# A change to a kernel

A Trainium2 kernel in raw Bass. Each change is traced through the code before it is run; then its result is given, and at the end why.

## The inputs

From the reference program:

~~~python
kernel_name = 'mk_metaformer_d2_conv_nhwc128_3f5a04'
~~~

The reference program's inputs, by name, type and shape:

~~~text
x: float32 [32, 56, 56, 128]
L0_conv_rpb_table: float32 [169, 4]
L0_conv_w_qkv: float32 [384, 128]
L0_conv_w_proj: float32 [128, 128]
L0_conv_b_proj: float32 [128]
L0_ffn_router_w: float32 [128, 8]
L0_ffn_router_b: float32 [8]
L0_ffn_expert_w: float32 [8, 128, 128]
L0_ffn_expert_b: float32 [8, 128]
L1_conv_Wf: float32 [128, 260]
L1_conv_bf: float32 [260]
L1_conv_k0: float32 [3, 3, 1, 128]
L1_conv_k1: float32 [5, 5, 1, 128]
L1_conv_k2: float32 [7, 7, 1, 128]
L1_conv_Wh: float32 [128, 128]
L1_conv_bh: float32 [128]
L1_conv_gamma: float32 [128]
L1_conv_beta: float32 [128]
L1_conv_Wp: float32 [128, 128]
L1_conv_bp: float32 [128]
L1_ffn_W: float32 [128, 128]
L1_ffn_V: float32 [128, 128]
L1_ffn_gamma: float32 [128]
L1_ffn_beta: float32 [128]
~~~

## The kernel

This version passes the check below. Parts that the changes do not touch are left out, as marked.

~~~python
from contextlib import ExitStack
import concourse.bass as bass
from concourse import mybir
F32 = mybir.dt.float32
ALU = mybir.AluOpType
ACT = mybir.ActivationFunctionType
AX = mybir.AxisListType
P = 128
C = 128
IMG = 56
PIX = IMG * IMG
WS = 7
SHIFT = 3
WTOK = WS * WS
HEADS = 4
# ... lines 16 to 18 left out
BANK = 512
MANY = 1 << 20
class Step:
    def __init__(self, loop, unroll, off):
        self.loop, self.unroll, self.off = loop, unroll, off
        self.is_static = isinstance(loop, int)
    def __add__(self, k):
        return Step(self.loop, self.unroll, self.off + k)
    def __sub__(self, k):
        return self + -k
    def val(self, scale=1, plus=0):
        return self.loop * (self.unroll * scale) + (self.off * scale + plus)
    def slot(self, n):
        assert self.unroll % n == 0
        return self.off % n
    def turn(self, n, scale=1, plus=0):
        return self.loop * (self.unroll // n * scale) + (self.off // n * scale + plus)
# ... lines 36 to 48 left out
def hold(eng, sem, value, ticks):
    eng.wait_ge(sem, value)
    eng.sem_inc(ticks, 1)
# ... lines 52 to 54 left out
    def sb(self, name, shape):
        return self.ctx.enter_context(self.nc.sbuf_tensor(f"{self.name}_{name}", shape, F32))
    def ps(self, name, shape):
        return self.ctx.enter_context(self.nc.psum_tensor(f"{self.name}_{name}", shape, F32))
    def sem(self, name):
        self.used.append(self.ctx.enter_context(self.nc.semaphore(f"{self.name}_{name}")))
        return self.used[-1]
# ... lines 62 to 76 left out
def attention_stage(nc, B, x_win, w_qkv_t, w_proj_t, b_proj, rpb_rev, shift_mask, ident, x1):
# ... lines 78 to 82 left out
    S = Stage(nc, "att")
    with S.ctx:
# ... lines 85 to 114 left out
        ticks = S.sem("ticks")
# ... lines 116 to 147 left out
        def _(sp):
# ... lines 149 to 151 left out
            SIDE = 2 * WS - 1
            for h in range(HEADS):
                for r1 in range(WS):
                    off = h * SIDE * SIDE + (WS - 1 - r1) * SIDE + WS - 1
                    sp.dma_start(dram(rel_dram, (h * WTOK + r1 * WS) * WTOK, [(WS, WS), (WTOK, WS), (1, WS)]),
                                 dram(rpb_rev, off, [(SIDE, WS), (-1, WS), (1, WS)])).then_inc(rel_spread, 16)
# ... lines 158 to 162 left out
            def load(n):
                s = n.slot(8)
                for odd in range(2):
                    src = dram(x_win, n.val(W * WTOK * C, odd * WTOK * C),
                               [(C, WTOK), (2 * WTOK * C, PAIRS), (1, C)])
                    sp.dma_start(xin[odd * 64:odd * 64 + WTOK, s, :, :], src).then_inc(x_in[s], 16)
            def step(n, first, last):
# ... lines 170 to 177 left out
                for odd in range(2):
                    for part in range(2):
                        at = part * IMG * 28 * C + n.off % 8 * WTOK * 4 * C + odd * C
                        sp.dma_start(dram(x1, Step(n.loop, 1, n.off // 8).val(PIX * C, at),
                                          [(4 * C, WTOK), (2 * C, 2), (1, C)]),
                                     x1s[odd * 64:odd * 64 + WTOK, n.slot(4), 2 * part:2 * part + 2, :])\
# ... lines 184 to 189 left out
        def _(pool):
# ... lines 191 to 197 left out
            def norm(n):
                a, s = n.slot(4), n.slot(8)
                hold(pool, stats, n.val(1, 1), ticks)
                pool.tensor_scalar(rstd[:, a, :], mv[:, a, :, 1], EPS, None, ALU.add).then_inc(eps_added, 1)
                pool.wait_ge(eps_added, n.val(1, 1))
                pool.tensor_tensor(rstd[:, a, :], rstd[:, a, :], halfneg[:], ALU.pow).then_inc(rstd_done, 1)
                pool.wait_ge(rstd_done, n.val(1, 1))
                pool.sem_inc(ticks, 1)
                for t in range(PAIRS):
                    ins = pool.tensor_scalar(xn[:, a, t, :], xin[:, s, t, :], mv[:, a, t, 0:1],
                                             rstd[:, a, t:t + 1], ALU.subtract, ALU.mult)
                ins.then_inc(normed, 1)
                pool.wait_ge(normed, n.val(1, 1))
                pool.tensor_tensor(xin[:, s, :, :], xin[:, s, :, :],
                                   bproj[:].unsqueeze(1).to_broadcast([P, PAIRS, C]), ALU.add).then_inc(bproj_added, 1)
            def step(n, first, last):
                if first == 0:
                    norm(n)
                    norm(n + 1)
                if last < -2:
# ... lines 218 to 220 left out
                    norm(n + 2)
            run_steps(pool, N, U, step)
        @block.scalar
        def _(act):
# ... lines 225 to 230 left out
            def qk(n):
                act.wait_ge(f1_full, n.val(2, 1))
                act.activation(qT[:], pf[:, 1, 0:W * WTOK], ACT.Copy, scale=SCALE).then_inc(q_out, 1)
# ... lines 234 to 238 left out
            def probs_by_key(n):
                for half in range(2):
                    act.wait_ge(turned[half], n.val(1, 1))
                    copy(prT[:, half, :, :].rearrange("t q i -> t (q i)"), pb[:, half, :]).then_inc(prT_out[half], 1)
# ... lines 243 to 270 left out
        def _(dve):
# ... lines 272 to 277 left out
            for kind in range(2):
                for h in range(HEADS):
                    dve.tensor_tensor(bias[:, kind, h, :].rearrange("p (q j) -> p q j", j=WTOK),
                                      mask[:, kind, :].rearrange("p (q j) -> p q j", j=WTOK),
                                      relb[:, h, :].unsqueeze(1).to_broadcast([P, PAIRS, WTOK]),
                                      ALU.add).then_inc(bias_built, 1)
# ... lines 284 to 292 left out
            def softmax_front(n, kind):
                dve.wait_ge(scored, n.val(1, 1))
                dve.tensor_tensor(sc[:].rearrange("p (q h) j -> p h q j", h=HEADS)[:, :, :, 0:WTOK],
                                  psc[:, :, 0:PAIRS * WTOK].rearrange("p h (q j) -> p h q j", j=WTOK),
                                  bias[:, kind, :, :].rearrange("p h (q j) -> p h q j", j=WTOK), ALU.add).then_inc(biased, 1)
# ... lines 298 to 303 left out
            def softmax_back(n):
                dve.wait_ge(exped, n.val(1, 1))
                dve.tensor_reduce(sm[:], pr[:, :, 0:WTOK], AX.X, ALU.add).then_inc(summed, 1)
# ... lines 307 to 312 left out
            def residual(n, first):
# ... lines 314 to 317 left out
                dve.tensor_tensor(x1s[:, n.slot(4), :, :].rearrange("p q c -> p (q c)"), pb[:, 1, :],
                                  xin[:, n.slot(8), :, :].rearrange("p q c -> p (q c)"), ALU.add).then_inc(x1_ready, 1)
# ... lines 320 to 338 left out
        def _(pe):
# ... lines 340 to 355 left out
            def values(n):
                pe.wait_ge(q_out, n.val(1, 1))
                wv = wqkv[:, 2 * C:3 * C].rearrange("c (g o d) -> c o g d", o=2, d=HD)
                for w in range(W):
                    for odd in range(2):
                        ins = pe.matmul(pf[odd * 64:odd * 64 + WTOK, 1, w * 64:(w + 1) * 64],
                                        xnT[:, w * WTOK:(w + 1) * WTOK], wv[:, odd], start=True, stop=True)
# ... lines 363 to 375 left out
            def turn_probs(n, first):
# ... lines 377 to 379 left out
                for half in range(2):
                    if half == 1 and first >= 1:
                        hold(pe, x1_ready, n.val(), ticks)
                    for pair in range(PAIRS):
                        at = pair * HEADS + 2 * half
                        ins = pe.transpose(pb[:, half, pair * P:(pair + 1) * P],
                                           pr[:, at:at + 2, :].rearrange("p h j -> p (h j)"), idn[:])
                    ins.then_inc(turned[half], 1)
            def attend(n):
                hold(pe, v_out, n.val(1, 1), ticks)
                for half in range(2):
                    hold(pe, prT_out[half], n.val(1, 1), ticks)
# ... lines 392 to 397 left out
                                        prT[k0:k0 + WTOK, g, pair, i0:i0 + WTOK], start=True, stop=True)
                ins.then_inc(attended, 1)
            def project(n):
                pe.wait_ge(oT_out, n.val(1, 1))
                for pair in range(PAIRS):
                    ins = pe.matmul(pb[:, 1, pair * C:(pair + 1) * C],
                                    oT[:, 2 * pair:2 * pair + 2, :].rearrange("c w t -> c (w t)"), wproj[:],
                                    start=True, stop=True)
                ins.then_inc(projected, 1)
            def step(n, first, last):
                if first == 0:
                    turn(n, 0)
                    qk(n, 0)
                    values(n)
                if last < -1:
                    turn(n + 1, 1)
                scores(n, first)
                if first >= 1:
                    turn_probs(n - 1, first - 1)
                if last < -1:
                    qk(n + 1, 1)
                if first >= 1:
                    attend(n - 1)
                if last < -1:
                    values(n + 1)
                if first >= 1:
                    project(n - 1)
                if last == -1:
                    turn_probs(n, first)
                    attend(n)
                    project(n)
            run_steps(pe, N, U // 2, step)
def expert_stage(nc, B, x1, router_w, router_b, expert_w, expert_b, erank, ident, x2):
    T = 7
    GROUP = T * P
    N = B * PIX // GROUP
    EPS = 1e-5
    E = EXPERTS
# ... lines 436 to 442 stand in the diff
        idn = S.sb("idn", [P, P])
        wr = S.sb("wr", [C, E])
        wr_last = S.sb("wr_last", [C, E])
        we = S.sb("we", [C, E, C])
        we_last = S.sb("we_last", [C, E, C])
        rank = S.sb("rank", [P, E])
        halfneg = S.sb("halfneg", [P, T])
        xin = S.sb("xin", [P, 4, T, C])
        stat = S.sb("stat", [P, 2, T, 6])
        mv = S.sb("mv", [P, 2, T, 2])
        rstd = S.sb("rstd", [P, 2, T])
        nmean = S.sb("nmean", [P, 2, T])
        xn = S.sb("xn", [P, 2, T, C])
        xnT = S.sb("xnT", [C, 2, T, P])
        rest = S.sb("rest", [P, T, E])
        hit = S.sb("hit", [P, 2, T, E])
        ranked = S.sb("ranked", [P, 2, T, E])
        one = S.sb("one", [P, 2, T, E])
        best = S.sb("best", [P, 2, T])
        top = S.sb("top", [P, 2, T])
        gap = S.sb("gap", [P, T])
        share = S.sb("share", [P, 2, T])
        part = S.sb("part", [P, 2, T, E])
# ... lines 466 to 473 stand in the diff
        pe_out = S.ps("pe_out", [P, 2, 2, BANK])
        ticks = S.sem("ticks")
        const_in = S.sem("const_in")
        filled = S.sem("filled")
        centred = S.sem("centred")
        x_in = S.sems("x_in", 4)
        stats_part, stats = S.sem("stats_part"), S.sem("stats")
        eps_added, rstd_done, normed = S.sem("eps_added"), S.sem("rstd_done"), S.sem("normed")
        nmean_done, normed_act = S.sem("nmean_done"), S.sem("normed_act")
        turned, xT_out = S.sems("turned", 2), S.sems("xT_out", 2)
        logits_made = S.sem("logits_made")
        routing = S.sem("routing")
# ... lines 486 to 496 stand in the diff
        def _(sp):
            for dst, src in ((idn[:], ident), (wr[:], router_w), (wr_last[:], row_to_all(router_w, E, (C - 1) * E)),
                             (we[:], dram(expert_w, 0, [(C, C), (C * C, E), (1, C)])),
                             (we_last[:], dram(expert_w, (C - 1) * C, [(0, C), (C * C, E), (1, C)])), (rank[:], erank)):
                sp.dma_start(dst, src).then_inc(const_in, 16)
            sp.wait_ge(centred, 2)
            sp.dma_start(wr[C - 1:C, :], dram(router_b, 0, [(E, 1), (1, E)])).then_inc(const_in, 16)
            sp.dma_start(we[C - 1:C, :, :], dram(expert_b, 0, [(E * C, 1), (C, E), (1, C)])).then_inc(const_in, 16)
            def load(n):
                sp.dma_start(xin[:, n.slot(4), :, :], dram(x1, n.val(GROUP * C), [(T * C, P), (1, T * C)]))\
                  .then_inc(x_in[n.slot(4)], 16)
            def step(n, first, last):
                if first == 0:
                    for k in range(3):
                        load(n + k)
                if last < -3:
                    if first >= 1:
                        hold(sp, mixing, n.val(T * MIX), ticks)
                    load(n + 3)
                hold(sp, mixed, n.val(T, T), ticks)
                sp.dma_start(dram(x2, n.val(GROUP * C), [(T * C, P), (1, T * C)]), acc[:, n.slot(4), :, :])\
                  .then_inc(x2_out[n.slot(4)], 16)
            run_steps(sp, N, U, step, 5)
            for s in range(4):
                sp.wait_ge(x2_out[s], 16 * ((N + 3 - s) // 4))
        @block.gpsimd
        def _(pool):
            pool.memset(halfneg[:], -0.5).then_inc(filled, 1)
            pool.memset(xn[:], 1.0).then_inc(filled, 1)
            pool.wait_ge(filled, 2)
            def scale(n, first):
                a = n.slot(2)
                if first >= 2:
                    hold(pool, normed_act, n.val(1, -1), ticks)
                hold(pool, stats, n.val(1, 1), ticks)
                pool.tensor_scalar(rstd[:, a, :], mv[:, a, :, 1], EPS, None, ALU.add).then_inc(eps_added, 1)
                pool.wait_ge(eps_added, n.val(1, 1))
                pool.tensor_tensor(rstd[:, a, :], rstd[:, a, :], halfneg[:], ALU.pow).then_inc(rstd_done, 1)
            def norm(n, t):
                a = n.slot(2)
                if t == 0:
                    hold(pool, rstd_done, n.val(1, 1), ticks)
                pool.tensor_scalar(xn[:, a, t, 0:C - 1], xin[:, n.slot(4), t, 0:C - 1], mv[:, a, t, 0:1],
                                   rstd[:, a, t:t + 1], ALU.subtract, ALU.mult).then_inc(normed, 1)
            def pair(n, t, first):
                b = (n.off * T + t) % 2
                hold(pool, scaled_ready, n.val(T, t + 1), ticks)
                pool.tensor_tensor(paired[:, b, :, :], scaled[:, b, 0:2, :], scaled[:, b, 2:4, :], ALU.add)\
                    .then_inc(paired_ready, 1)
            def join(n, t, first):
                b = (n.off * T + t) % 2
# ... lines 548 to 555 stand in the diff
                        scale(n + k, k)
                        for t in range(TP):
# ... lines 558 to 569 stand in the diff
            def front(n, first):
                if first >= 1:
                    act.wait_ge(expert_done, n.val(T, -T))
                    act.sem_inc(ticks, 1)
# ... lines 574 to 586 stand in the diff
                act.activation(share[:, 1, :], gap[:], ACT.Sigmoid).then_inc(shares_ready, 1)
# ... lines 588 to 607 stand in the diff
                    pick(n, t, first)
                    if last < -1:
                        if t == 0:
# ... lines 611 to 618 stand in the diff
            dve.wait_ge(const_in, CONSTS)
            dve.tensor_tensor(wr[:], wr[:], wr_last[:], ALU.subtract).then_inc(centred, 1)
            dve.tensor_tensor(we[:], we[:], we_last[:], ALU.subtract).then_inc(centred, 1)
            def layer_stats(n, t0, t1):
                a, s = n.slot(2), n.slot(4)
                if t0 == 0:
                    hold(dve, x_in[s], n.turn(4, 16, 16), ticks)
                for t in range(t0, t1):
                    dve.bn_stats(stat[:, a, t, :], xin[:, s, t, :]).then_inc(stats_part, 1)
            def negate(n):
                a = n.slot(2)
                hold(dve, rstd_done, n.val(1, 1), ticks)
                dve.scalar_tensor_tensor(out=nmean[:, a, TP:T], in0=mv[:, a, TP:T, 0], scalar=-1.0, in1=rstd[:, a, TP:T],
                                         op0=ALU.mult, op1=ALU.mult).then_inc(nmean_done, 1)
            def layer_stats_end(n):
                a = n.slot(2)
                hold(dve, stats_part, n.val(T, T), ticks)
                for t in range(T):
                    ins = dve.bn_aggr(mv[:, a, t, :], stat[:, a, t, :])
                ins.then_inc(stats, 1)
            ranks = rank[:].unsqueeze(1).to_broadcast([P, T, E])
            def wide(x):
                return x.unsqueeze(2).to_broadcast([P, T, E])
            def route(n, k):
                if k == 0:
                    dve.wait_ge(logits_made, n.val(1, 1))
                else:
                    dve.wait_ge(routing, n.val(ROUTE_OPS, k))
                if k == 12:
                    hold(dve, shares_ready, n.val(1, 1), ticks)
                logit = pr[:, 0:T * E].rearrange("p (t e) -> p t e", e=E)
                i = 0 if k <= 5 else 1
                x = (logit, rest[:])[i]
                if k in (0, 6):
                    ins = dve.tensor_reduce(best[:, i, :], x, AX.X, ALU.max)
                elif k in (1, 8):
                    ins = dve.tensor_tensor(hit[:, i, :, :], x, wide(best[:, i, :]), ALU.is_equal)
                elif k in (2, 9):
# ... lines 657 to 659 left out
                elif k in (4, 11):
                    ins = dve.tensor_tensor(one[:, i, :, :], ranked[:, i, :, :], wide(top[:, i, :]), ALU.is_equal)
                elif k == 5:
                    ins = dve.scalar_tensor_tensor(out=rest[:], in0=one[:, 0, :, :], scalar=NOT_CHOSEN,
                                                   in1=logit, op0=ALU.mult, op1=ALU.add)
                elif k == 7:
                    ins = dve.tensor_tensor(gap[:], best[:, 1, :], best[:, 0, :], ALU.subtract)
                elif k in (12, 13):
                    ins = dve.tensor_tensor(part[:, k - 12, :, :], one[:, k - 12, :, :], wide(share[:, k - 12, :]), ALU.mult)
                else:
                    ins = dve.tensor_tensor(gate[:, n.slot(2), :, :], part[:, 0, :, :], part[:, 1, :, :], ALU.add)
                ins.then_inc(routing, 1)
            def route_between(n, t, place, more):
                k = 6 * (t - 1) + place - 4
                if more and 0 <= k < ROUTE_OPS:
                    route(n + 1, k)
            def gated(n, t, e, into, start=False, onto=None):
                g = gate[:, n.slot(2), t, e:e + 1]
                src = pe_out[:, (n.off * T + t) % 2, 0, e * C:(e + 1) * C]
                if start:
                    dve.tensor_scalar(into, src, g, None, ALU.mult).then_inc(mixing, 1)
                else:
                    dve.scalar_tensor_tensor(out=into, in0=src, scalar=g, in1=into if onto is None else onto, op0=ALU.mult, op1=ALU.add)\
                       .then_inc(mixing, 1)
            def mix(n, t, first, more):
                b = (n.off * T + t) % 2
                if first >= 1 or t >= 2:
                    hold(dve, joined, n.val(T, t - 1), ticks)
                if t == 0:
                    hold(dve, routing, n.val(ROUTE_OPS, ROUTE_OPS), ticks)
                dve.wait_ge(expert_done, n.val(T, t + 1))
                gated(n, t, 1, odd[:, b, :], start=True)
                route_between(n, t, 0, more)
                if t == 0 and first >= 4:
                    hold(dve, x2_out[n.slot(4)], n.turn(4, 16), ticks)
                gated(n, t, 0, acc[:, n.slot(4), t, :], onto=xin[:, n.slot(4), t, :])
                route_between(n, t, 1, more)
# ... lines 697 to 704 stand in the diff
                route_between(n, t, 4, more)
                hold(dve, mixing, n.val(T * MIX, MIX * t + 2), ticks)
                gated(n, t, 2, acc[:, n.slot(4), t, :])
                route_between(n, t, 5, more)
            def tile_of(n, t):
                m, u = (n, t) if t >= 0 else (n - 1, T - 1)
                return acc[:, m.slot(4), u, :], (n.off * T + t) % 2
            def add_odd(n, t):
                a, b = tile_of(n, t)
                hold(dve, mixing, n.val(T * MIX, MIX * (t + 1)), ticks)
                dve.tensor_tensor(a, a, odd[:, b, :], ALU.add).then_inc(joined, 1)
            def add_others(n, t):
                a, b = tile_of(n, t)
                hold(dve, joined, n.val(T, t + 1), ticks)
                dve.wait_ge(others_ready, n.val(T, t + 1))
                dve.tensor_tensor(a, a, others[:, b, :], ALU.add).then_inc(mixed, 1)
            def step(n, first, last):
                if first == 0:
                    for k in range(3):
                        if k >= 1:
                            negate(n + k - 1)
                        if k == 2:
                            hold(dve, normed, n.val(TP, TP), ticks)
                        layer_stats(n + k, 0, T)
                        layer_stats_end(n + k)
                    for k in range(ROUTE_OPS):
                        route(n, k)
                more = last < -1
                for t in range(T):
                    mix(n, t, first, more)
                    if last < -2 and t == 2:
                        negate(n + 2)
                    if last < -3 and t == 5:
                        hold(dve, normed, n.val(TP, 2 * TP), ticks)
                        layer_stats(n + 3, 0, 4)
                    if last < -3 and t == 6:
                        layer_stats(n + 3, 4, T)
                if not more:
                    add_odd(n, T - 1)
                    add_others(n, T - 1)
                if last < -3:
                    layer_stats_end(n + 3)
            run_steps(dve, N, U, step, 4)
        @block.tensor
        def _(pe):
            pe.wait_ge(const_in, CONSTS + BIASES)
            def turn(n, first):
                hold(pe, normed_act, n.val(1, 1), ticks)
                pe.wait_ge(normed, n.val(TP, TP))
                for b, (t0, t1) in enumerate(HALVES):
                    if first >= 1:
                        pe.wait_ge(xT_out[b], n.val())
                    for t in range(t0, t1):
                        ins = pe.transpose(px[:, b, (t - t0) * P:(t - t0 + 1) * P], xn[:, n.slot(2), t, :], idn[:])
                    ins.then_inc(turned[b], 1)
            def logits(n, first):
                pe.wait_ge(xT_out[1], n.val(1, 1))
                if first >= 1:
                    pe.wait_ge(routing, n.val(ROUTE_OPS))
                for t in range(T):
                    ins = pe.matmul(pr[:, t * E:(t + 1) * E], xnT[:, n.slot(2), t, :], wr[:], start=True, stop=True)
                ins.then_inc(logits_made, 1)
# ... lines 767 to 773 stand in the diff
                                    we[:, half * 4:half * 4 + 4, :].rearrange("d e c -> d (e c)"), start=True, stop=True)
                ins.then_inc(expert_done, 1)
            def step(n, first, last):
                if first == 0:
                    turn(n, 0)
                    logits(n, 0)
                for t in range(T):
                    experts(n, t, first)
                    if last < -1:
                        if t == 0:
                            turn(n + 1, 1)
                        if t == 1:
                            logits(n + 1, 1)
            run_steps(pe, N, U, step, 4)
ROW = 64
QUAD = 4
GROUPS = C // QUAD
ODD = IMG // 2 + 1
EVEN = IMG // 2
BLOCKS = (2, 3, 4)
FURTHEST = (64, 128, 192)
G_LEN = tuple(P - 1 + P * b for b in BLOCKS)
G_OFF = (0, G_LEN[0], G_LEN[0] + G_LEN[1])
G_ALL = sum(G_LEN)
TILES = 28
GRP = 4
PART = 2 * IMG
def load_quads(eng, dst, src, n, sem):
    for half in range(2):
        for row, real, rows in ((0, SHIFT, 48), (48, SHIFT + 48, 5), (IMG - SHIFT, 0, SHIFT)):
            p0 = half * IMG + real
            eng.dma_start(dst[p0:p0 + rows, :, :].rearrange("p k c -> p (k c)"),
                          dram(src, n.val(PIX * C, (half * IMG + row) * TILES * C), [(TILES * C, rows), (1, TILES * C)]))\
               .then_inc(sem, 16)
def quad_columns(g):
    at = g + SHIFT
    if at < WS:
        return [(0, 2, 0, 4, at)]
    return [(0, 1, 0, 4, at), (1, 1, 0, 3, at), (1, 1, 3, 1, at - IMG)]
def focal_input_stage(nc, B, x2, Wf, bf, ident, q, c0, gates):
# ... lines 814 to 821 left out
    S = Stage(nc, "foc")
    with S.ctx:
# ... lines 824 to 839 left out
        py = S.ps("py", [P, 2, GRP, BANK // 2])
        ticks = S.sem("ticks")
# ... lines 842 to 844 left out
        nmean_done, normed, normed_act = S.sem("nmean_done"), S.sem("normed"), S.sem("normed_act")
# ... lines 846 to 851 left out
        def image(n):
            return Step(n.loop, 2, n.off // NG), n.off % NG
# ... lines 854 to 856 left out
        def _(sp):
# ... lines 858 to 861 left out
            def step(n, first, last):
# ... lines 863 to 867 left out
                if c == 0 and last < -2 * NG:
                    hold(sp, normed, n.val(1, NG), ticks)
                    hold(sp, normed_act, n.val(1, NG), ticks)
# ... lines 871 to 879 left out
                for half, j0 in ((0, 0), (1, 1)):
                    sp.dma_start(dram(gates, m.val(EVEN, half * ROW * 4 * B * EVEN), [(4 * B * EVEN, ROW), (B * EVEN, 4), (1, EVEN)]),
                                 gs[(1 - half) * ROW:(2 - half) * ROW, s, :, j0:j0 + EVEN]).then_inc(g_out[s], 16)
# ... lines 883 to 889 left out
        def _(pool):
# ... lines 891 to 894 left out
            def scale(n):
                a = n.slot(7)
                hold(pool, stats, n.val(1, 1), ticks)
                pool.tensor_scalar(rstd[:, a, :], mv[:, a, :, 1], EPS, None, ALU.add).then_inc(eps_added, 1)
                pool.wait_ge(eps_added, n.val(1, 1))
                pool.tensor_tensor(rstd[:, a, :], rstd[:, a, :], halfneg[0:PART, :], ALU.pow).then_inc(rstd_done, 1)
            def norm(n, first):
                m, c = image(n)
                a = n.slot(7)
                if first >= 2:
                    hold(pool, turned, n.val(1, -1), ticks)
                hold(pool, nmean_done, n.val(1, 1), ticks)
                for t in range(HERE):
                    ins = pool.tensor_scalar(xn[:, n.slot(2), t, 0:C - 1], xin[:, m.slot(2), GRP * c + t, 0:C - 1],
                                             rstd[:, a, t:t + 1], nmean[:, a, t:t + 1], ALU.mult, ALU.add)
                ins.then_inc(normed, 1)
            def step(n, first, last):
                if first == 0:
                    scale(n)
                    for k in range(9):
                        scale(n + k + 1)
                        norm(n + k, k)
                if last < -10:
                    scale(n + 10)
                if last < -9:
                    norm(n + 9, first + 9)
            run_steps(pool, N, U, step, AHEAD)
        @block.scalar
        def _(act):
            act.wait_ge(filled, 3)
            def norm(n, first):
                m, c = image(n)
                a = n.slot(7)
                if first >= 2:
                    hold(act, turned, n.val(1, -1), ticks)
                hold(act, nmean_done, n.val(1, 1), ticks)
                for t in range(HERE, GRP):
                    ins = act.activation(xn[:, n.slot(2), t, 0:C - 1], xin[:, m.slot(2), GRP * c + t, 0:C - 1], ACT.Identity,
                                         bias=nmean[:, a, t:t + 1], scale=rstd[:, a, t:t + 1])
                ins.then_inc(normed_act, 1)
            def query(n, first):
# ... lines 936 to 939 left out
                at = c * ROWS8 * IMG
                act.activation(qs[:, m.slot(2), at:at + ROWS8 * IMG], pq[:, n.slot(2), 0:ROWS8 * IMG], ACT.Copy).then_inc(q_read, 1)
# ... lines 942 to 953 left out
            def step(n, first, last):
                if first == 0:
                    for k in range(9):
                        norm(n + k, k)
                query(n, first)
                if last < -9:
                    norm(n + 9, first + 9)
# ... lines 961 to 963 left out
        def _(dve):
# ... lines 965 to 982 left out
            def negate(n, first):
                a = n.slot(7)
                hold(dve, rstd_done, n.val(1, 1), ticks)
                if first >= 7:
                    hold(dve, normed, n.val(1, -6), ticks)
                    hold(dve, normed_act, n.val(1, -6), ticks)
                dve.scalar_tensor_tensor(out=nmean[:, a, :], in0=mv[:, a, :, 0], scalar=-1.0, in1=rstd[:, a, :],
                                         op0=ALU.mult, op1=ALU.mult).then_inc(nmean_done, 1)
            def spread(n, first):
# ... lines 992 to 998 left out
                for h0, hn, k0, kn, at in quad_columns(c):
                    at += h0 * EVEN + k0 * WS
                    last_col = at + (hn - 1) * EVEN + (kn - 1) * WS
                    to = xnT[:, s, 1:1 + IMG, at:last_col + 1:WS] if last_col > at else xnT[:, s, 1:1 + IMG, at:at + 1]
# ... lines 1003 to 1024 left out
        def _(pe):
            pe.wait_ge(const_in, CONSTS + BIASES)
            def turn(n, first):
                hold(pe, normed, n.val(1, 1), ticks)
                hold(pe, normed_act, n.val(1, 1), ticks)
# ... lines 1030 to 1062 left out
def convolution_stage(nc, B, c0, gates, kernels, gap_mask, ctx_all):
# ... lines 1064 to 1070 left out
    S = Stage(nc, "conv")
    with S.ctx:
# ... lines 1073 to 1075 left out
        gate = S.sb("gate", [P, 4, B, EVEN])
# ... lines 1077 to 1092 left out
        ticks = S.sem("ticks")
# ... lines 1094 to 1108 left out
        def _(sp):
            sp.wait_ge(zeroed, 1)
            for k, size in enumerate(TAPS):
                r = size // 2
                at = G_OFF[k] + P - 1 + FURTHEST[k] - r * ROW - r
                for row in range(size):
                    sp.dma_start(gvec[:, at + row * ROW:at + row * ROW + size],
                                 dram(kernels[k], row * size, [(size * size, C), (1, size)])).then_inc(taps_in, 16)
            sp.dma_start(gate[:], gates).then_inc(const_in, 16)
# ... lines 1118 to 1138 left out
            def step(n, first, last):
                if n.off % PER != PER - 1:
                    return
                g = Step(n.loop, U // PER, n.off // PER)
# ... lines 1143 to 1159 left out
        def _(pool):
# ... lines 1161 to 1163 left out
            def step(n, first, last):
# ... lines 1165 to 1168 left out
                pool.tensor_tensor(g2[:], c2[:, n.slot(2), :, :], gate[:, 1, :, :], ALU.mult).then_inc(gated2, 1)
            run_steps(pool, N, U, step, AHEAD)
        @block.scalar
        def _(act):
            act.wait_ge(zeroed, 2)
            act.wait_ge(const_in, 32)
            def gelu(k, n, first):
# ... lines 1176 to 1186 left out
                for half in range(2):
                    b = slice(half * HALF, (half + 1) * HALF)
                    if k < 2:
                        ins = act.activation(dst[:, n.slot(slots), b, :],
                                             pc[k][:, half, 0:HALF * EVEN].rearrange("p (b i) -> p b i", i=EVEN),
                                             ACT.Gelu, scale=gap[:])
                        continue
                    pairs = pc[k][:, half, 0:HALF * ODD].rearrange("p (b i) -> p b i", i=ODD)
                    for row in range(2):
                        at, to = (1 - row) * ROW, row * ROW
                        ins = act.activation(dst[to:to + ROW, n.slot(slots), b, :], pairs[at:at + ROW, :, row:row + EVEN],
                                             ACT.Gelu, scale=gap[at:at + ROW, :])
                ins.then_inc(activated[k], 1)
            def average(n, first):
# ... lines 1201 to 1204 left out
                act.activation(glob[:], pm[:, 0:B], ACT.Gelu, scale=1.0 / PIX).then_inc(glob_ready, 1)
# ... lines 1206 to 1220 left out
        def _(dve):
            dve.wait_ge(const_in, 32)
            def products(n, first):
                s = n.slot(2)
                dve.wait_ge(activated[2], n.val(1, 1))
                dve.tensor_reduce(pooled[:], c3[:, s, :, :], AX.X, ALU.add).then_inc(pooled_part, 1)
                if first >= 1:
                    dve.wait_ge(combined, n.val())
                dve.tensor_tensor(g3[:], c3[:, s, :, :], gate[:, 2, :, :], ALU.mult).then_inc(gated3, 1)
# ... lines 1230 to 1232 left out
                dve.tensor_tensor(g3[:], g3[:], g1[:], ALU.add).then_inc(summed, 1)
            def first_gate(n, first):
# ... lines 1235 to 1238 left out
                dve.tensor_tensor(g1[:], c1[:, n.slot(4), :, :], gate[:, 0, :, :], ALU.mult).then_inc(gated1, 1)
            def combine(n, first):
                g = Step(n.loop, U // PER, n.off // PER)
# ... lines 1242 to 1245 left out
                dve.tensor_tensor(g1[:], gate[:, 3, :, :], glob[:].unsqueeze(2).to_broadcast([P, B, EVEN]),
                                  ALU.mult).then_inc(gglob, 1)
                dve.wait_ge(gglob, n.val(1, 1))
                dve.tensor_tensor(g3[:], g3[:], g1[:], ALU.add).then_inc(summed_glob, 1)
                dve.wait_ge(summed_glob, n.val(1, 1))
                if first >= 2 * PER and n.off % PER == 0:
# ... lines 1252 to 1255 left out
                dve.tensor_tensor(out[:, s, :, n.off % PER, :], g3[:], g2[:], ALU.add).then_inc(combined, 1)
# ... lines 1257 to 1264 left out
        def _(pe):
            pe.wait_ge(zeroed, 2)
            def convolve(k, n, first, group_first):
                g = Step(n.loop, U // PER, n.off // PER)
                ch, s = n.off % PER, g.slot(2)
# ... lines 1270 to 1280 left out
                for blk in order:
# ... lines 1282 to 1284 left out
                    for half in range(2):
                        b = slice(half * HALF, (half + 1) * HALF)
                        ins = pe.matmul(pc[k][:, half, 0:HALF * wide].rearrange("p (b i) -> p b i", i=wide)[:, :, i0:i1],
# ... lines 1288 to 1310 left out
def focal_output_stage(nc, B, ctx_all, q, x2, Wh, bh, gamma, beta, Wp, bp, ident, x3, gram):
# ... lines 1312 to 1320 left out
    S = Stage(nc, "mod")
    with S.ctx:
# ... lines 1323 to 1354 left out
        ticks = S.sem("ticks")
        const_in, filled = S.sem("const_in"), S.sem("filled")
        scaled, beta_wide, sums_made, centred, bias_built = (S.sem(k) for k in ("scaled", "beta_wide", "sums_made", "centred", "bias_built"))
        c_in, q_in, x_in = S.sems("c_in", 2), S.sems("q_in", 2), S.sems("x_in", 2)
        x_biased = S.sem("x_biased")
        turned, cT_out, modulated, gated = S.sem("turned"), S.sem("cT_out"), S.sem("modulated"), S.sem("gated")
# ... lines 1361 to 1367 left out
        def image(n):
            return Step(n.loop, 2, n.off // NG), n.off % NG
        @block.sync
        def _(sp):
# ... lines 1372 to 1375 left out
            def load_cq(m):
                s = m.slot(2)
                for half in range(2):
                    p0 = half * IMG
                    sp.dma_start(cin[p0:p0 + IMG, s, :, :].rearrange("p (g c) i -> p g (c i)", c=QUAD),
                                 dram(ctx_all, m.val(EVEN * QUAD, half * ROW * B * EVEN * QUAD),
# ... lines 1382 to 1384 left out
            def store(n):
                m, c = image(n)
                s = m.slot(2)
                for h0, hn, k0, kn, at in quad_columns(c):
                    for h in range(h0, h0 + hn):
                        col = at + h * EVEN + k0 * WS
                        sp.dma_start(dram(x3, m.val(PIX * C, col * C), [(IMG * C, IMG), (WS * C, kn), (1, C)]),
                                     xin[h * IMG:(h + 1) * IMG, s, GRP * c + k0:GRP * c + k0 + kn, :]).then_inc(x3_out[s], 16)
            def step(n, first, last):
# ... lines 1394 to 1398 left out
                if c == 0 and last < -2 * NG:
                    hold(sp, turned, n.val(1, NG), ticks)
                    hold(sp, gated, n.val(1, NG), ticks)
# ... lines 1402 to 1415 left out
        def _(pool):
# ... lines 1417 to 1424 left out
            def add_bias(n):
# ... lines 1426 to 1429 left out
                pool.tensor_tensor(x, x, brow[0:TOK, :].unsqueeze(1).to_broadcast([TOK, GRP, C]), ALU.add)\
# ... lines 1431 to 1448 left out
        def _(act):
# ... lines 1450 to 1456 left out
            def square(n):
                m, c = image(n)
                rows = slice(c * ROWS8, (c + 1) * ROWS8)
                hold(act, gated, n.val(1, 1), ticks)
                act.activation(sq[:, m.slot(2), :, :, rows], yT[:, m.slot(2), :, :, rows], ACT.Square).then_inc(squared, 1)
            def norm_z(n, first):
# ... lines 1463 to 1467 left out
                for t in range(GRP):
                    ins = act.activation(z[:, b, t, 0:C], xin[:, m.slot(2), GRP * c + t, :], ACT.Identity,
                                         bias=nmean[:, b, t:t + 1], scale=rstd[:, b, GRP + t:GRP + t + 1])
# ... lines 1471 to 1490 left out
        def _(dve):
# ... lines 1492 to 1494 left out
            dve.tensor_scalar(wpg[:], wp[:], gcol[:], None, ALU.mult).then_inc(scaled, 1)
            dve.wait_ge(sums_made, 2)
            dve.tensor_tensor(brow[:], pm[:, 0, 0:C], bpr[:], ALU.add).then_inc(bias_built, 1)
            dve.tensor_tensor(wpx[:, 0:C], wpg[:], pm[:, 1, 0:C], ALU.subtract).then_inc(centred, 1)
            def gate(n, first):
# ... lines 1500 to 1509 left out
                for h, a, wide in ((0, 0, EVEN), (1, 0, EVEN - SHIFT), (1, EVEN - SHIFT, SHIFT)):
                    real = (h * EVEN + a + SHIFT) % IMG
                    ins = dve.scalar_tensor_tensor(out=yT[:, s, a:a + wide, h, rows].rearrange("p a r -> p r a"),
                                                   in0=mod[:, :, real:real + wide], scalar=hcol[:, 0:1],
                                                   in1=qry[:, :, real:real + wide], op0=ALU.add, op1=ALU.mult)
                ins.then_inc(gated, 1)
# ... lines 1516 to 1521 left out
            def y_variance(n):
                b = n.slot(2)
                hold(dve, mean_squared, n.val(1, 1), ticks)
                return dve.scalar_tensor_tensor(out=var[:, b, 0:GRP], in0=pz[0:TOK, b, :, C + 1], scalar=EPS, in1=msq[:],
                                                op0=ALU.add, op1=ALU.subtract)
            def residual(n):
# ... lines 1528 to 1531 left out
                for t in range(GRP):
                    x = xin[:, m.slot(2), GRP * c + t, :]
                    ins = dve.scalar_tensor_tensor(out=x, in0=pz[0:TOK, b, t, 0:C], scalar=rstd[:, b, t:t + 1], in1=x,
                                                   op0=ALU.mult, op1=ALU.add)
# ... lines 1536 to 1547 left out
            def x_variance(n):
                hold(dve, stats, n.val(1, 1), ticks)
                return dve.tensor_scalar(var[:, n.slot(2), GRP:2 * GRP], mv[:, n.slot(2), :, 1], EPS_T, None, ALU.add)
# ... lines 1551 to 1558 left out
            def step(n, first, last):
                if first == 0:
                    for k in range(9):
                        gate(n + k, k)
# ... lines 1563 to 1565 left out
                if last < -9:
                    gate(n + 9, first + 9)
# ... lines 1568 to 1587 left out
        def _(pe):
# ... lines 1589 to 1592 left out
            pe.wait_ge(scaled, 1)
# ... lines 1594 to 1605 left out
            def modulator(n, first):
                if first >= 2:
                    hold(pe, gated, n.val(1, -1), ticks)
# ... lines 1609 to 1612 left out
            def project(n, first):
                m, c = image(n)
                b = n.slot(2)
                if c == 0:
                    hold(pe, gated, m.val(NG, NG), ticks)
# ... lines 1618 to 1649 left out
def recurrent_stage(nc, B, x3, gram, W, w_t, v_t, gamma, beta, ident, out):
# ... lines 1651 to 1653 left out
    SUB = 4
    TT = TC // SUB
    ROWS = TT * B
# ... lines 1657 to 1659 left out
    S = Stage(nc, "rec")
    with S.ctx:
# ... lines 1662 to 1692 left out
        ticks = S.sem("ticks")
# ... lines 1694 to 1704 left out
        def column(t):
            at = (t % SUB) * ROWS + (t // SUB) * B
            return slice(at, at + B)
# ... lines 1708 to 1734 left out
        def _(pool):
# ... lines 1736 to 1745 left out
            def norm(n):
                a = n.slot(2)
                hold(pool, stats, n.val(1, 1), ticks)
                pool.tensor_scalar(rstd[:, a, :], mv[:, a, :, 1], EPS_T, None, ALU.add).then_inc(eps_added, 1)
                pool.wait_ge(eps_added, n.val(1, 1))
                pool.tensor_tensor(rstd[:, a, :], rstd[:, a, :], halfneg[0:ROWS, :], ALU.pow).then_inc(rstd_done, 1)
                hold(pool, rstd_done, n.val(1, 1), ticks)
                for t in range(SUB):
                    ins = pool.tensor_scalar(xn[:, a, t, 0:C - 1], xin[:, n.slot(4), t, 0:C - 1], mv[:, a, t, 0:1],
                                             rstd[:, a, t:t + 1], ALU.subtract, ALU.mult)
                ins.then_inc(normed, 1)
            def step(n, first, last):
                if first == 0:
                    norm(n)
                    norm(n + 1)
                if last < -2:
                    pool.wait_ge(turned, n.val(1, 1))
                    norm(n + 2)
# ... lines 1764 to 1777 left out
        def _(dve):
# ... lines 1779 to 1790 left out
            then(dve.tensor_scalar(cols[:, 3:4], cols[:, 3:4], EPS, None, ALU.add))
# ... lines 1792 to 1815 left out
            def finish(n, first):
# ... lines 1817 to 1820 left out
                dve.tensor_tensor(res[:, n.slot(2), :, :], pout[0:ROWS, :].rearrange("p (s c) -> p s c", c=C),
                                  xin[:, n.slot(4), :, :], ALU.add).then_inc(res_made, 1)
# ... lines 1823 to 1840 left out
        def _(pe):
# ... lines 1842 to 1874 left out
            def add(n, cs, before):
# ... lines 1876 to 1879 left out
            def step(n, first, last):
# ... lines 1881 to 1886 left out
                for t in range(TC):
                    cs = column(t)
                    if t == 0 and first == 0:
                        add(n, cs, y0[:])
                    else:
                        before = yT[:, a, column(t - 1)] if t else yT[:, 1 - a, column(TC - 1)]
                        pe.wait_ge(moved, n.val(TC, t))
                        add(n, cs, before)
# ... lines 1895 to 1992 left out
~~~

## The check

Each version is built for the chip and then run in the instruction-level simulator with its race detector on. The run must end, and the outputs must be finite and agree with the reference within bounds. A version can fail by a data race, a semaphore race, a deadlock, NaN or inf, wrong values, a read of memory that it has not written, or a refusal by the build. The simulator fills memory that was never written with NaN and refuses most reads of bytes that still belong to an earlier tile. The race detector takes semaphore waits and drains, with what follows from them, as order. Queue order serves between TensorE's matmuls and transposes, except in the row-tile case below; on another engine it does not order a compute instruction's write after an earlier compute instruction's read, whatever the distance. It also counts as data races, when nothing orders them, two engines on one PSUM bank and 32-partition quadrant, reads included; two matmuls from different row tiles of one tiling mode into one bank and quadrant; and two Pool instructions in which different Q7 cores both read or both write the same 16 partitions, the cores being counted from each operand's start partition. A wait on an engine's compute instruction covers its earlier compute instructions. Most reads of SBUF or PSUM bytes last written under another tensor's name are refused, padding included.

## Change 1, to the kernel above

~~~diff
--- before.py
+++ after.py
@@ -436,7 +436,7 @@
     NOT_CHOSEN = -1e38
     ROUTE_OPS = 15
     GAP_READY = 8
-    TP = 5
+    TP = 3
     U = 4
     S = Stage(nc, "moe")
     with S.ctx:
@@ -466,8 +466,9 @@
         gate = S.sb("gate", [P, 2, T, E])
         acc = S.sb("acc", [P, 4, T, C])
         odd = S.sb("odd", [P, 2, C])
-        scaled = S.sb("scaled", [P, 2, 4, C])
+        scaled = S.sb("scaled", [P, 2, 5, C])
         paired = S.sb("paired", [P, 2, 2, C])
+        quad = S.sb("quad", [P, 2, C])
         others = S.sb("others", [P, 2, C])
         px = S.ps("px", [P, 2, BANK])
         pr = S.ps("pr", [P, BANK])
@@ -486,11 +487,11 @@
         shares_ready = S.sem("shares_ready")
         expert_done = S.sem("expert_done")
         mixing, joined, mixed = S.sem("mixing"), S.sem("joined"), S.sem("mixed")
-        scaled_ready, paired_ready, others_ready = S.sem("scaled_ready"), S.sem("paired_ready"), S.sem("others_ready")
+        scaled_ready, paired_ready, quad_ready, others_ready = (S.sem(k) for k in ("scaled_ready", "paired_ready", "quad_ready", "others_ready"))
         x2_out = S.sems("x2_out", 4)
         block = S.block()
         HALVES = ((0, 4), (4, T))
-        MIX = 4
+        MIX = 3
         CONSTS = 16 * 6
         BIASES = 16 * 2
         @block.sync
@@ -548,8 +549,11 @@
                 if first >= 1 or t >= 2:
                     hold(pool, mixed, n.val(T, t - 1), ticks)
                 pool.wait_ge(paired_ready, n.val(T, t + 1))
-                pool.tensor_tensor(others[:, b, :], paired[:, b, 0, :], paired[:, b, 1, :], ALU.add)\
-                    .then_inc(others_ready, 1)
+                pool.tensor_tensor(quad[:, b, :], paired[:, b, 0, :], paired[:, b, 1, :], ALU.add).then_inc(quad_ready, 1)
+            def join_fifth(n, t):
+                b = (n.off * T + t) % 2
+                pool.wait_ge(quad_ready, n.val(T, t + 1))
+                pool.tensor_tensor(others[:, b, :], quad[:, b, :], scaled[:, b, 4, :], ALU.add).then_inc(others_ready, 1)
             def step(n, first, last):
                 if first == 0:
                     for k in range(2):
@@ -558,12 +562,13 @@
                             norm(n + k, t)
                 for t in range(T):
                     pair(n, t, first)
-                    if 1 <= t <= TP and last < -2:
-                        norm(n + 2, t - 1)
+                    if t in (1, 3, 5) and last < -2:
+                        norm(n + 2, t // 2)
                     join(n, t, first)
                     if t == 0 and last < -2:
                         scale(n + 2, first + 2)
                         hold(pool, turned[1], n.val(1, 1), ticks)
+                    join_fifth(n, t)
             run_steps(pool, N, U, step, 4)
         @block.scalar
         def _(act):
@@ -574,13 +579,14 @@
                 for b, (t0, t1) in enumerate(HALVES):
                     act.wait_ge(turned[b], n.val(1, 1))
                     act.activation(xnT[:, n.slot(2), t0:t1, :], px[:, b, 0:(t1 - t0) * P], ACT.Copy).then_inc(xT_out[b], 1)
-            def norm(n):
+            def norm(n, t0, t1):
                 a = n.slot(2)
                 hold(act, nmean_done, n.val(1, 1), ticks)
-                for t in range(TP, T):
+                for t in range(t0, t1):
                     ins = act.activation(xn[:, a, t, 0:C - 1], xin[:, n.slot(4), t, 0:C - 1], ACT.Identity,
                                          bias=nmean[:, a, t:t + 1], scale=rstd[:, a, t:t + 1])
-                ins.then_inc(normed_act, 1)
+                if t1 == T:
+                    ins.then_inc(normed_act, 1)
             def shares(n):
                 act.wait_ge(routing, n.val(ROUTE_OPS, GAP_READY))
                 act.activation(share[:, 0, :], gap[:], ACT.Sigmoid, scale=-1.0)
@@ -588,20 +594,21 @@
             def pick(n, t, first):
                 b = (n.off * T + t) % 2
                 if first >= 1 or t >= 2:
-                    act.wait_ge(paired_ready, n.val(T, t - 1))
+                    act.wait_ge(others_ready, n.val(T, t - 1))
                     act.sem_inc(ticks, 1)
                 if t == 0:
                     hold(act, routing, n.val(ROUTE_OPS, ROUTE_OPS), ticks)
                 act.wait_ge(expert_done, n.val(T, t + 1))
-                for e in range(4):
-                    g = gate[:, n.slot(2), t, 4 + e:5 + e]
-                    ins = act.activation(scaled[:, b, e, :], pe_out[:, b, 1, e * C:(e + 1) * C], ACT.Identity, scale=g)
+                for e in range(5):
+                    half, at = divmod(3 + e, 4)
+                    ins = act.activation(scaled[:, b, e, :], pe_out[:, b, half, at * C:(at + 1) * C], ACT.Identity,
+                                         scale=gate[:, n.slot(2), t, 3 + e:4 + e])
                 ins.then_inc(scaled_ready, 1)
             def step(n, first, last):
                 if first == 0:
                     act.wait_ge(filled, 2)
-                    norm(n)
-                    norm(n + 1)
+                    norm(n, TP, T)
+                    norm(n + 1, TP, T)
                     front(n, 0)
                     shares(n)
                 for t in range(T):
@@ -611,8 +618,8 @@
                             front(n + 1, first)
                         if t == 2:
                             shares(n + 1)
-                    if t == 4 and last < -2:
-                        norm(n + 2)
+                    if t >= TP and last < -2:
+                        norm(n + 2, t, t + 1)
             run_steps(act, N, U, step, 4)
         @block.vector
         def _(dve):
@@ -697,8 +704,6 @@
                 if first >= 1 or t >= 1:
                     add_odd(n, t - 1)
                 route_between(n, t, 2, more)
-                hold(dve, mixing, n.val(T * MIX, MIX * t + 1), ticks)
-                gated(n, t, 3, odd[:, b, :])
                 route_between(n, t, 3, more)
                 if first >= 1 or t >= 1:
                     add_others(n, t - 1)
@@ -767,7 +772,7 @@
             def experts(n, t, first):
                 b = (n.off * T + t) % 2
                 if first >= 1 or t >= 2:
-                    hold(pe, mixing, n.val(T * 4, 4 * (t - 1)), ticks)
+                    hold(pe, mixing, n.val(T * MIX, MIX * (t - 1)), ticks)
                     hold(pe, scaled_ready, n.val(T, t - 1), ticks)
                 for half in range(2):
                     ins = pe.matmul(pe_out[:, b, half, :], xnT[:, n.slot(2), t, :],
~~~

### Trace

1. Hunks in order.
 - TP 5→3: Pool normalises tiles 0..2 and ACT 3..6; touches xn, nmean, normed and normed_act.
 - SBUF: scaled grows to [P,2,5,C]; new quad [P,2,C].
 - New semaphore quad_ready; MIX 4→3.
 - join writes quad; new join_fifth writes others.
 - Pool step: norm at t = 1, 3, 5; join_fifth ends each trip.
 - ACT norm takes a tile range.
 - pick waits others_ready instead of paired_ready and reads five experts, 3..7, from pe_out.
 - ACT step: norm(n + 2, t, t + 1) for t ≥ 3.
 - DVE mix loses expert 3.
 - PE experts waits with MIX.

2. TP. Pool: `if t in (1, 3, 5)` gives `t // 2` = 0, 1, 2, so all three tiles are written and normed rises by 3 per n. PE's `pe.wait_ge(normed, n.val(TP, TP))` needs 3(n+1), which agrees. ACT at t = 3, 4, 5, 6 writes tiles 3..6, and only `if t1 == T` increments normed_act, once per n. DVE's negate covers `TP:T` = 3..6 and is issued at t == 2 for n+2, so ACT's wait on nmean_done at t = 3 can be met. Repeating that hold four times per n with the same value is harmless.

3. Does the split norm overwrite xn too early? xn slot (n+2)%2 was last read by turn(n). ACT waited turned[0] and turned[1] at n+1 in front(n), earlier on its own queue. Pool has `hold(pool, turned[1], n.val(1, 1), ticks)` at t = 0, before norm at t = 1. Both are ordered after the transposes. Pool's scale(n+2) waits normed_act at n+1, which is reached only at ACT's tile 6 of norm(n); every ACT read of rstd and nmean in that slot is earlier, and a wait covers earlier ACT instructions. No overwrite.

4. layer_stats_end(n+3) rewrites mv slot (n+1)%2. The wait before it in step n is `hold(dve, normed, n.val(TP, 2 * TP), ticks)` = 3n+6, meaning Pool's norm(n+1) is complete. In the prologue DVE waits normed ≥ 3, which Pool's norm of n = 0 supplies. That chain does not stall.

5. MIX. In mix the increments per tile are now expert 1 into odd, expert 0 into acc, expert 2 into acc: three. `MIX * t + 2` before expert 2 waits for the first two; add_odd waits 3(t+1). For t = 0, values are 2 then 3. PE at t = 2 waits 3·1 = 3, tile 0 finished; at n = 1, t = 0 it waits 21−3 = 18, tile 5 of n = 0 finished. SP's `n.val(T * MIX)` is 21n. The removed `hold` on MIX*t+1 served only expert 3's read of odd, removed with it. The counts agree.

6. Pool's join chain. join writes quad after paired_ready; join_fifth waits quad_ready at 7n+t+1 and then reads quad and scaled[:, b, 4, :], whose writer is ACT's e = 4, covered by scaled_ready in pair. quad slot b at tile t is overwritten after `hold(pool, mixed, n.val(T, t - 1), ticks)`, i.e. after tile t−2 was added by DVE, which itself waited others_ready of t−2. Thus join_fifth(t−2) has finished. The same wait protects others[b] from an early overwrite by join_fifth. paired[b] at t: its last reader, join(t−2), was awaited through quad_ready. All operands are SBUF, full 128 partitions from partition 0, so each Q7 core stays on its own partitions.

7. scaled reuse. pick(t) writes scaled[b] last read by pair(t−2) and join_fifth(t−2). `act.wait_ge(others_ready, n.val(T, t - 1))` covers both. Does it form a cycle? others_ready of t−2 needs mixed of t−4, which DVE issues in mix(t−3); mix(t−3) needs expert_done of t−3, which needs older tiles only. No cycle.

8. pick's reads of PSUM. pe_out is [P, 2, 2, BANK], so every (b, half) pair is 512 fp32 = one 2 KiB bank. For e = 0, `divmod(3 + e, 4)` = divmod(3, 4) = (0, 3): ACT reads pe_out[:, b, 0, 384:512]. For e = 1..4 it is (1, 0)..(1, 3). The gate columns 3..7 match these experts, so the values are right. The bank for e = 0, however, is half 0.

9. Who else uses half 0? DVE's gated: `src = pe_out[:, (n.off * T + t) % 2, 0, e * C:(e + 1) * C]` for e = 1, 0, 2, on all 128 partitions. Before the change ACT read half 1 only, so the engines had separate banks. The Trainium skill's PSUM page says that ScalarE and VectorE reading the same bank and quadrant collide, even at disjoint columns and read against read.

10. Does any wait separate them? n = 0, t = 0: ACT waits routing ≥ 15 and `expert_done` ≥ 1, then reads half 0. DVE waits routing ≥ 15 and `dve.wait_ge(expert_done, n.val(T, t + 1))` ≥ 1, then issues expert 1 from half 0 of b = 0. Both are released by the same increment. DVE's first wait on ACT's work for this tile is others_ready in add_others, called from mix(t+1), after all three reads. ACT's waits on DVE's work for this tile come later still: nothing in pick refers to mixing. Middle trip t = 3: ACT waits others_ready ≥ 2 (tile 1), DVE waits joined ≥ 2 (tile 1); neither concerns tile 3. Last tile: the same pair of waits. So ACT's e = 0 read and DVE's reads of one bank are unordered in every tile.

11. Remaining places. The PE rewrite of pe_out[b] waits both mixing and scaled_ready of tile t−2, so it follows both engines. New SBUF use is 1 KiB for scaled and 1 KiB for quad per partition; the total cannot be formed from the printed lines. The extra semaphore is entered through S.sem like its neighbours; the Stage class's remaining lines are left out.

12. Weighing. Counters, buffer reuse and queue progress all close, and the arithmetic still sums eight experts. What stands is the ACT read of expert 3 in bank (b, 0) beside DVE's reads of experts 0, 1 and 2 there, unordered from the first tile on. A refusal by the build over space is only a remote possibility. The forecast is a PSUM bank conflict reported as a data race in the expert stage.

Verdict before the run: it fails with a data race (chance of passing: 4 in 100).

### Result

The version failed with a data race.

~~~text
PsumBankConflict: PSUM bank conflict (core 0): DVE READ(moe_pe_out) and the earlier Activation READ(moe_pe_out) both use PSUM bank 3, partitions 0-31, and nothing orders them: the earlier instruction is Activation instruction #2061 and engine DVE is only synchronized with Activation instructions through #2060.
Prior Instruction I-5148 : ACT Activation wait:S[moe_expert_done]>=1 out=[dt.float32@moe_scaled_set:[[1280, 128], [1, 128]]] in=[dt.float32@moe_pe_out_set+384:[[2048, 128], [1, 128]], 0, dt.float32@moe_gate_set+3:[[112, 128], [1, 1]], 0] func=ActivationFunctionType.Identity 
Current Instruction I-6569 : DVE TensorScalarPtr wait:S[moe_expert_done]>=1 out=[dt.float32@moe_odd_set:[[256, 128], [1, 128]]] in=[dt.float32@moe_pe_out_set+128:[[2048, 128], [1, 128]], dt.float32@moe_gate_set+1:[[112, 128], [1, 1]]] op0=AluOpType.mult reverse0=False op1=AluOpType.bypass reverse1=False apply_transpose=False is_tensor_scalar_addr=False is_scalar_tensor_tensor=False is_tensor_tensor_scan=False negate_second_output=False  update:S[moe_mixing]++1
~~~

## Trying a fix

Steps 8 to 10 found it: ACT #2061, synchronized only through #2060, reads expert 3 at `moe_pe_out`+384; DVE reads expert 1 at +128, both bank 3 after `moe_expert_done` ≥ 1. ACT needs the tile's three `mixing` counts first; reading expert 3 last keeps its half-1 reads early.

~~~diff
--- before.py
+++ after.py
@@ -600,5 +600,7 @@
                     hold(act, routing, n.val(ROUTE_OPS, ROUTE_OPS), ticks)
                 act.wait_ge(expert_done, n.val(T, t + 1))
-                for e in range(5):
+                for e in (1, 2, 3, 4, 0):
+                    if e == 0:
+                        act.wait_ge(mixing, n.val(T * MIX, MIX * (t + 1)))
                     half, at = divmod(3 + e, 4)
                     ins = act.activation(scaled[:, b, e, :], pe_out[:, b, half, at * C:(at + 1) * C], ACT.Identity,
~~~

Expert 3 now follows all three DVE reads of its bank, and PE's `scaled_ready` wait keeps later use behind it. The increment stays on the last activation. The new risk is a cycle: `mix(t)` needs `others_ready` only through tile t−1, and its waits on `logits_made` and `shares_ready` rest on earlier picks, so the queues should advance. A fault hidden behind the first message is the main remaining doubt. Chance of passing: 88 in 100.

The patched version passed the check.

The pass bears out the missing order, in the simulator and not on a chip. The patch cures the fault: ACT reads expert 3 after DVE's three reads of its tile. It gives up their overlap, and `scaled_ready` follows DVE's expert 2. Having DVE wait for ACT instead is another place, not run. The cause's "#2061, synchronized only through #2060" misassigns the number: DVE is the engine synchronized with Activation through #2060.

## Why change 1 failed

The deciding rule is the Trainium skill's on its PSUM page: two engines may not use one bank and quadrant together, reads included and disjoint columns included. Before the change the split by half protected these lines: ACT read half 1 only, all of half 0 belonged to DVE, and each half is its own bank.

On a chip the run would suffer if the reads overlap: the page measured ScalarE-read against VectorE-read as `PSUM_COLLISION`, mostly with wrong data.

The trace in hindsight. The deciding steps are 8 to 10, and they hold. Recounted: `MIX` gives 21 per n, PE's wait at n = 1, t = 0 is 21 − 3 = 18, and scaled and quad each add 1 KiB per partition.

The failing run settles the missing order for the first tile. It stopped there, so it did not test the later tiles of step 10 or the closures of steps 3 to 7, apart from step 4's prologue wait, which DVE had passed. The patched version keeps the `quad` and `others_ready` chain and the `MIX` counts, and completes. Step 11 left the space total open; the failing version reached the run, so the build accepted it. No second fault showed in the patched version.

To carry over. When a change moves work between engines that use PSUM, recompute the bank and the 32-partition quadrants of every moved access, and look for waits that order it, directly or through other engines, against each other engine's access there; disjoint columns and read-only access do not make it safe.
